# A change to a kernel

A Trainium2 kernel in raw Bass. Each change is traced through the code before it is run; then its result is given, and at the end why.

## The inputs

The reference program's inputs, by name, type and shape:

~~~text
x: float32 [32, 64, 256]
ctx_2048: float32 [32, 64, 256]
mask_BxS2_bf1: bool [32, 64]
L0_xattn_ln1_w: float32 [256]
L0_xattn_ln1_b: float32 [256]
L0_xattn_q_w: float32 [256, 256]
L0_xattn_q_b: float32 [256]
L0_xattn_k_w: float32 [256, 256]
L0_xattn_k_b: float32 [256]
L0_xattn_v_w: float32 [256, 256]
L0_xattn_v_b: float32 [256]
L0_xattn_cproj_w: float32 [256, 256]
L0_xattn_cproj_b: float32 [256]
L0_xattn_ln2_w: float32 [256]
L0_xattn_ln2_b: float32 [256]
L0_xattn_fc_w: float32 [256, 1024]
L0_xattn_fc_b: float32 [1024]
L0_xattn_proj_w: float32 [1024, 256]
L0_xattn_proj_b: float32 [256]
~~~

## The kernel

This version passes the check below. Parts that the changes do not touch are left out, as marked.

~~~python
from contextlib import ExitStack
import numpy as np
import concourse.bass as bass
from concourse import mybir
F32 = mybir.dt.float32
F32R = mybir.dt.float32r
BF16 = mybir.dt.bfloat16
U8 = mybir.dt.uint8
ALU = mybir.AluOpType
ACT = mybir.ActivationFunctionType
AX = mybir.AxisListType
P = 128
B, S, D, H = 32, 64, 256, 16
HD = D // H
INNER = 4 * D
N = B * S
KC = D // P
MB = INNER // P
GT = 256
TT = GT // P
# ... lines 21 to 37 left out
COLS = {"ln1_w": 0, "ln1_b": 2, "q_b": 4, "k_b": 6, "v_b": 8, "ln2_w": 10, "ln2_b": 12, "fc_b": 14,
        "q_b0": 14 + MB, "k_b0": 16 + MB}
N_COLS = 18 + MB
TILE = 32
QUADS = P // TILE
class Group:
    def __init__(self, j, c):
        self.j, self.c = j, c
        self.slot = c % 2
    def count(self, per_group, k=0):
        const = per_group * self.c + k
        if isinstance(self.j, int):
            return 2 * per_group * self.j + const
        return self.j * (2 * per_group) + const
    def loads(self, per_load, before=0):
        const = per_load * (self.c // 2 + 1 - before)
        if isinstance(self.j, int):
            return per_load * self.j + const
        return self.j * per_load + const
    def stacks(self, per_group, before=0):
        return per_group * ((self.c + 1) // 2 - before)
    def start(self):
        return self.count(GT)
def wait(eng, sem, value):
    if isinstance(value, int) and value <= 0:
        return
    eng.wait_ge(sem, value)
def build(nc, x, ctx_t, mask, cols, cproj_b, proj_b, q_w0, k_w0, q_w, k_w, v_w, cproj_w, fc_w, proj_w, out):
# ... lines 66 to 69 left out
    with ExitStack() as stack:
# ... lines 71 to 77 left out
        w_raw = {n: sb(f"w_raw_{n}", [P, KC, D]) for n in names}
        w_hi = {n: sb(f"w_hi_{n}", [P, KC, D], F32R) for n in names}
        w_lo = {n: sb(f"w_lo_{n}", [P, KC, D], F32R) for n in names}
        fc_raw = sb("fc_raw", [P, KC, INNER])
        fc_hi = sb("fc_hi", [P, KC, INNER], F32R)
        fc_lo = sb("fc_lo", [P, KC, INNER], F32R)
# ... lines 84 to 86 left out
        col = sb("col", [P, N_COLS])
        q_bias = sb("q_bias", [P, KC])
# ... lines 89 to 98 left out
        c_bias = sb("c_bias", [P, D])
        cb_rows = sb("cb_rows", [P, D])
# ... lines 101 to 110 left out
        x_in = [sb(f"x_in{s}", [P, TT, D]) for s in range(3)]
        ctx_in = [sb(f"ctx_in{s}", [P, KC, GT]) for s in range(2)]
        ctx_hi = sb("ctx_hi", [P, KC, GT], F32R)
        ctx_lo = sb("ctx_lo", [P, KC, GT], F32R)
# ... lines 115 to 118 left out
        z = sb("z", [P, TT, D])
# ... lines 120 to 129 left out
        xb = [sb(f"xb{s}", [P, TT, D]) for s in range(2)]
# ... lines 131 to 138 left out
        hid = sb("hid", [P, TT, D])
        hb = [sb(f"hb{s}", [P, TT, D]) for s in range(2)]
# ... lines 141 to 144 left out
        z2 = sb("z2", [P, TT, D])
        z2_hi = sb("z2_hi", [P, KC, GT], F32R)
        z2_lo = sb("z2_lo", [P, KC, GT], F32R)
        gelu = fc_raw[:].rearrange("p k (m t) -> p (k m) t", t=GT)
# ... lines 149 to 153 left out
        w_raw["q0"] = lent[:, 1536:2048].rearrange("p (k d) -> p k d", k=KC)
        w_raw["k0"] = lent[:, 2048:2560].rearrange("p (k d) -> p k d", k=KC)
        vb_rep = lent[:, 2560:2816].rearrange("p (k t) -> p k t", k=KC)
        mask0 = lent[:, 2816:3072]
        for i, n in enumerate(("q0", "k0")):
            w_hi[n] = proj_hi[:, KC * i:KC * i + KC, :]
            w_lo[n] = proj_hi[:, KC * (2 + i):KC * (2 + i) + KC, :]
        y = [sb(f"y{s}", [P, TT, D]) for s in range(2)]
        front = psum("front", [P, QUADS, 512])
        bank0 = front[:, 0, :].rearrange("p (k t) -> p k t", k=2)
        bank1 = front[:, 1, :].rearrange("p (k t) -> p k t", k=2)
        scores = front[:, 2:4, :]
        quads = [front[:, 2 - 2 * p:4 - 2 * p, :].rearrange("p a (e c) -> p (a e) c", e=2) for p in range(TT)]
        bank4 = psum("bank4", [P, 2, 256])
        bank5 = psum("bank5", [P, 2, 256])
# ... lines 169 to 175 stand in the diff
        cb_loaded = sem("cb_loaded")
        pb_loaded = sem("pb_loaded")
        mask_loaded = sem("mask_loaded")
        x_loaded = [sem(f"x_loaded{s}") for s in range(3)]
        ctx_loaded = [sem(f"ctx_loaded{s}") for s in range(2)]
        stacked = [sem(f"stacked{s}") for s in range(2)]
# ... lines 182 to 192 left out
        w_high = {n: sem(f"w_high_{n}") for n in ("q", "k", "v", "c", "fc", "proj")}
        w_split = {n: sem(f"w_split_{n}") for n in ("q", "k", "v", "c", "fc", "proj")}
        for n in ("q0", "k0"):
            w_loaded[n], w_high[n], w_split[n] = sem(f"w_loaded_{n}"), sem(f"w_high_{n}"), sem(f"w_split_{n}")
# ... lines 197 to 206 left out
        bias_summed = sem("bias_summed")
        bias_ready = sem("bias_ready")
        k_made = sem("k_made")
        v_made = sem("v_made")
        z_turned = sem("z_turned")
        q_made = sem("q_made")
        scored = sem("scored")
        n_turned = sem("n_turned")
# ... lines 215 to 227 left out
        n_kept = sem("n_kept")
# ... lines 229 to 235 left out
        hid_made = sem("hid_made")
# ... lines 237 to 245 left out
        q_left = sem("q_left")
# ... lines 247 to 253 left out
        ctx_split = sem("ctx_split")
# ... lines 255 to 262 left out
        def ctx_parts(a):
            return (z2_hi, z2_lo) if a.c == 1 else (ctx_hi, ctx_lo)
        def in_tiles(ap):
            return ap.rearrange("p (t w) -> p t w", t=TT)
        def k_bank(a):
            return bank4 if a.c == 1 else bank0
# ... lines 269 to 275 stand in the diff
            return late(g) and g.count(1) == G - 1
        def fc_bank(g, m):
            return (bank5, bank6)[m % 2] if late(g) else (bank4, bank5)[m % 2]
        def mlp_out(g, t):
            if is_last(g) and t:
                return bank7[:, 0, :, :].rearrange("p k t -> p (k t)")
            return (bank4 if late(g) else bank6)[:, t, :]
# ... lines 283 to 291 left out
        def _(sp):
            def stack_mask(g):
                sp.dma_start(k_stack[g.slot][MASK_ROW:MASK_ROW + 1].rearrange("r h t m w -> r h (t m w)"),
                             mask_rows[g.c:g.c + 1].rearrange("r t m w -> r (t m w)").unsqueeze(1)
                             .broadcast_to([1, H // KC, KC * GT])) \
                  .then_inc(stacked[g.slot], 16)
            def stack_parts(g):
                for k in range(PARTS):
                    sp.wait_ge((k_lead, k_second, k_third)[k], g.count(1))
                    sp.wait_ge((q_lead, q_second, q_third)[k], g.count(1))
                    for n in range(SLOTS):
                        if max(K_SLOTS[n], Q_SLOTS[n]) == k:
                            k_at, q_at = K_SLOTS[n], PARTS + Q_SLOTS[n]
                            sp.dma_start(stack_kq[g.slot][n:MASK_ROW:SLOTS]
                                         .rearrange("r h s t m w -> r (h s) (t m w)"),
                                         parts[g.slot][:, k_at:q_at + 1:q_at - k_at]
                                         .rearrange("p s t m w -> p s (t m w)")) \
                              .then_inc(stacked[g.slot], 16)
            def first_step(c, b):
                load_w("k", w_raw["k"], k_w)
                load_w("q", w_raw["q"], q_w)
                load_w("c", w_raw["c"], cproj_w)
                load_row(cb_rows, cproj_b, cb_loaded)
                load_w("fc", fc_raw, fc_w)
# ... lines 316 to 331 left out
            def store(c):
                sp.wait_ge(y_made, c.count(1, 1))
                sp.dma_start(out_rows[:, bass.ds(c.count(TT), TT), :], y[c.slot][:]).then_inc(stored[c.slot], 16)
# ... lines 335 to 342 left out
            def load_x(g):
                wait(sp, z_made, g.count(1, -2))
                wait(sp, xb_made, g.count(1, -2))
                sp.dma_start(x_in[g.c % 3][:], x_rows[:, bass.ds(g.count(TT), TT), :]).then_inc(x_loaded[g.c % 3], 16)
            def load_ctx(g):
                wait(sp, ctx_split, g.count(1, -1))
                sp.dma_start(ctx_in[g.slot][:],
                             ctx_v[:, :, bass.ds(g.start(), GT)]).then_inc(ctx_loaded[g.slot], 16)
            def load_w(name, dst, w):
                sp.dma_start(dst[:], w.rearrange("(k p) n -> p k n", p=P)).then_inc(w_loaded[name], 16)
            def load_row(dst, v, loaded):
                sp.dma_start(dst[:], v.rearrange("(a n) -> a n", a=1).broadcast_to([P, D])).then_inc(loaded, 16)
            load_x(Group(0, 0))
            load_w("q0", w_raw["q0"], q_w0)
            sp.dma_start(col[:], cols[:, :]).then_inc(col_loaded, 16)
            sp.dma_start(mask0_u8[:], mask.rearrange("(a t) -> a t", a=1)[:, 0:GT].broadcast_to([P, GT])) \
              .then_inc(mask0_loaded, 16)
            load_w("v", w_raw["v"], v_w)
# ... lines 361 to 369 left out
            for t in range(TT):
                sp.wait_ge(y_made, last.count(1, 1 + t))
                sp.dma_start(out_rows[:, last.count(TT, t), :], y[last.slot][:, t, :]).then_inc(stored[last.slot], 16)
# ... lines 373 to 375 left out
        def _(pool):
            gp = nc.gpsimd
            gp.memset(ident[:], 0.0).then_inc(idents_zeroed, 1)
            gp.memset(ident_b[:], 0.0).then_inc(idents_zeroed, 1)
            gp.memset(power[:], -0.5)
            gp.memset(one_rows[:], 1.0).then_inc(one_rows_set, 1)
            pool.wait_ge(idents_zeroed, 2)
            for t in (ident, ident_b):
                gp.affine_select(out=t[:], in_=t[:], compare_op=ALU.not_equal, fill=1.0, base=0,
                                 pattern=[[-1, P]], channel_multiplier=1).then_inc(idents_ready, 1)
# ... lines 386 to 393 stand in the diff
                gp.tensor_tensor(rs1[:], ve1[:], power[:], ALU.pow).then_inc(rs1_made, 1)
            def x_and_bias(a):
                pool.wait_ge(x_loaded[a.c % 3], 16 * (a.c // 3 + 1))
                pool.wait_ge(bias_ready, 2)
                wait(pool, hid_made, a.count(2, -2))
                gp.tensor_tensor(xb[a.slot][:], x_in[a.c % 3][:],
                                 c_bias[:].unsqueeze(1).broadcast_to([P, TT, D]), ALU.add).then_inc(xb_made, 1)
            def rest_of_w(name):
                pool.wait_ge(w_high[name], 1)
                gp.tensor_tensor(w_lo[name][:], w_raw[name][:], w_hi[name][:].bitcast(F32),
                                 ALU.subtract).then_inc(w_split[name], 1)
            def third_k(a):
                third(a, "k", k_second, k_third)
            def third_q(a):
                third(a, "q", q_second, q_third)
            def first_step(c, b):
                for n in n0_parts:
                    gp.memset(n[:], 0.0)
                for bd in v_bd:
                    gp.memset(bd[:], 0.0).then_inc(v_zeroed, 1)
                pool.wait_ge(idents_ready, 2)
                pool.wait_ge(v_zeroed, 2)
                for n in n0_parts:
                    gp.memset(n[:, :, 2 * 2 * KC:2 * 2 * KC + 1], 1.0).then_inc(n0_set, 1)
                scale_1(c)
                pool.wait_ge(mask0_loaded, 16)
                gp.tensor_scalar(mask0[:], mask0_u8[:], 1.0, -MASKED, ALU.subtract, ALU.mult).then_inc(mask0_made, 1)
                pool.wait_ge(mask0_made, 1)
                pool.wait_ge(tables_made, 3)
                for w in range(2):
                    gp.tensor_scalar(sel[:, 0, :, w, :], mask0[:].rearrange("p (b k) -> p b k", k=S),
                                     row_of[:, 4 * KC:4 * KC + 1], pair_of[:, w:w + 1], ALU.mult,
                                     ALU.add).then_inc(sel_made, 1)
# ... lines 427 to 440 stand in the diff
                x_and_bias(b)
                pool.wait_ge(w_high["proj"], 1)
                gp.tensor_tensor(proj_lo[:], proj_raw[:], proj_hi[:].bitcast(F32),
                                 ALU.subtract).then_inc(w_split["proj"], 1)
                third_k(a)
                third_q(a)
# ... lines 447 to 451 left out
                rest_of_ctx(Group(0, 3))
                rest_of_o(b, 1)
                row_scale(b, 0)
                row_scale(b, 1)
            def full_step(a, b, c, ahead=True):
                third_k(a)
# ... lines 458 to 464 left out
                if ahead:
                    rest_of_ctx(Group(a.j, a.c + 1))
                rest_of_o(b, 1)
                row_scale(b, 0)
                row_scale(b, 1)
            def last_attention(b, c):
# ... lines 471 to 475 left out
                row_scale(b, 0)
                row_scale(b, 1)
# ... lines 478 to 481 left out
            def third(g, n, second, made):
                pool.wait_ge(second, g.count(1))
                wait(pool, stacked[g.slot], g.stacks(16 * LOADS, before=1))
                gp.tensor_tensor(part[n, 2][g.slot][:], rest[n][:], part[n, 1][g.slot][:],
                                 ALU.subtract).then_inc(made, 1)
            def row_scale(g, p):
                pool.wait_ge(var2_made, g.count(2, p + 1))
                gp.tensor_tensor(rs2[:, p:p + 1], ve2[:, p:p + 1], power[:, 0:1], ALU.pow).then_inc(rs2_made, 1)
            def keep_hidden(g, p):
                pool.wait_ge(hid_made, g.count(2, p + 1))
                if p == 0:
                    wait(pool, y_made, g.count(1, -1))
                pool.wait_ge(pb_loaded, 16)
                gp.tensor_tensor(hb[g.slot][:, p, :], hid[:, p, :], pb_rows[:], ALU.add).then_inc(hb_made, 1)
            def rest_of_o(g, p):
                pool.wait_ge(o_high, g.count(2, p + 1))
                wait(pool, projected, g.count(2, p))
                gp.tensor_tensor(o_lo[:], o[:], o_hi[:].bitcast(F32), ALU.subtract).then_inc(o_split, 1)
            run_steps(pool, first_step, second_step, full_step, last_attention, last_mlp)
        @block.scalar
        def _(act):
            sc = nc.scalar
            def fetch_table(func):
                sc.activation(table_scratch[:], one_rows[0:1, 0:1], func)
            def lead(g, n, made, bank, bias, first):
                act.wait_ge(made, g.count(1, 1))
                wait(act, stacked[g.slot], g.stacks(16 * LOADS, before=1))
# ... lines 509 to 512 left out
            def second(g, n, left, made):
                act.wait_ge(left, g.count(1))
                sc.copy(part[n, 1][g.slot][:], rest[n][:]).then_inc(made, 1)
            def keep_maxima(g, p):
                act.wait_ge(n_turned, g.count(2, p + 1))
                wait(act, n_stacked[p], g.count(16, -16))
                sc.copy(n_t[p][:], n_t_ps1 if g.c == 1 else n_t_ps).then_inc(n_kept, 1)
            def stack_maxima(g, p):
                act.wait_ge(n_kept, g.count(2, p + 1))
# ... lines 522 to 524 left out
            def exp(g, p):
                wait(act, weighed, g.count(2, p - 1))
# ... lines 527 to 531 left out
            def o_lead(g, p):
                act.wait_ge(o_made, g.count(2, p + 1))
                wait(act, projected, g.count(2, p))
                sc.copy(o_hi[:], o[:]).then_inc(o_high, 1)
# ... lines 536 to 543 left out
            def high_of_ctx(a):
                act.wait_ge(ctx_loaded[a.slot], a.loads(16))
# ... lines 546 to 548 left out
            def high_of_z2(c):
# ... lines 550 to 552 left out
                wait(act, fc_made, c.count(4))
                high(z2_hi, bank0, z2_high)
            def keep_v(a, zeroed=False):
# ... lines 556 to 558 left out
                wait(act, weighed, a.count(2, -2))
                for b in range(2):
                    for par in range(2):
                        last = sc.copy(
                            v_bd[a.slot][S * par:S * par + S, :, :, par, :]
# ... lines 564 to 567 left out
            def high_of_z(a):
                act.wait_ge(z_turned, a.count(1, 1))
                wait(act, q_made, a.count(1))
                high(z_hi, q_bank(a), z_high)
            def lead_k(a):
                lead(a, "k", k_made, k_bank(a), col[:, COLS["k_b"]:COLS["k_b"] + KC], k_lead)
            def lead_q(a):
                lead(a, "q", q_made, q_bank(a), q_bias, q_lead)
            def second_k(a):
                second(a, "k", k_left, k_second)
            def second_q(a):
                second(a, "q", q_left, q_second)
# ... lines 580 to 583 left out
            def scaled_high(name, dst, src, scale, chunks=range(KC)):
                for k in chunks:
                    sc.activation(dst[:, k, :], src[:, k, :], ACT.Copy,
                                  scale=col[:, COLS[scale] + k:COLS[scale] + k + 1]).then_inc(w_high[name], 1)
# ... lines 588 to 593 left out
            def keep_q(c):
                act.wait_ge(q_made, c.count(1, 1))
                act.wait_ge(bias_ready, 1)
                for m in range(KC):
                    last = sc.activation(q_f[:, m, :], bank1[:, m, :], ACT.Identity, bias=q_bias0[:, m:m + 1])
                last.then_inc(q_kept, 1)
            def keep_first_maxima(c, p):
                act.wait_ge(n_turned, c.count(2, p + 1))
                sc.copy(n0_t[p][:], n0_ps[p]).then_inc(n_kept, 1)
            def first_exp(c, p):
                wait(act, weighed, c.count(2, p - 1))
                for a in range(2):
                    act.wait_ge(shifted, c.count(4, 2 * p + a + 1))
                    sc.activation(probs[p][:].rearrange("p (m i) b q -> p i m (b q)", m=KC)[:, 2 * a:2 * a + 2, :, :],
                                  quads[p][:, 2 * a:2 * a + 2, :].rearrange("p i (m c) -> p i m c", m=KC),
                                  ACT.Exp, scale=SCALE).then_inc(exped, 1)
            def first_step(c, b):
                act.dma_start(ctx_in[0][:], ctx_v[:, :, 0:GT]).then_inc(ctx_loaded[0], 16)
                act.dma_start(w_raw["k0"], k_w0.rearrange("(k p) n -> p k n", p=P)).then_inc(w_loaded["k0"], 16)
                act.wait_ge(one_rows_set, 1)
                fetch_table(ACT.Exp)
                high_of_ctx(c)
                act.wait_ge(w_loaded["k0"], 16)
                high(w_hi["k0"], w_raw["k0"], w_high["k0"])
                act.wait_ge(w_loaded["q0"], 16)
                act.wait_ge(col_loaded, 16)
                scaled_high("q0", w_hi["q0"], w_raw["q0"], "ln1_w")
                high_of_z(c)
                act.wait_ge(w_loaded["v"], 16)
                high(w_hi["v"], w_raw["v"], w_high["v"])
                half_of_tables()
                keep_q(c)
# ... lines 626 to 654 stand in the diff
                keep_v(b, zeroed=True)
                high_of_z(a)
                act.wait_ge(bias_ready, 3)
                chunk(c, 0)
                act.wait_ge(w_loaded["proj"], 16)
                high(proj_hi, proj_raw, w_high["proj"])
# ... lines 661 to 668 left out
                second_k(a)
# ... lines 670 to 672 left out
                fetch_table(ACT.Exp)
                exp(b, 0)
                exp(b, 1)
                o_lead(b, 0)
                high_of_ctx(Group(0, 3))
                o_lead(b, 1)
# ... lines 679 to 681 left out
            def full_step(a, b, c, ahead=True):
                fetch_table(ACT.Exp)
# ... lines 684 to 688 left out
                second_k(a)
# ... lines 690 to 692 left out
                fetch_table(ACT.Gelu_apprx_tanh)
                chunk(c, 0)
                keep_v(a)
                o_lead(b, 0)
# ... lines 697 to 700 left out
                o_lead(b, 1)
# ... lines 702 to 706 left out
            def last_attention(b, c):
                fetch_table(ACT.Exp)
# ... lines 709 to 713 left out
                fetch_table(ACT.Gelu_apprx_tanh)
                chunk(c, 0)
                o_lead(b, 0)
                chunk(c, 1)
                chunk(c, 2)
                o_lead(b, 1)
# ... lines 720 to 726 left out
        def _(dve):
            ve = nc.vector
            def rest_of_w(name):
                dve.wait_ge(w_high[name], 1)
                ve.tensor_tensor(w_lo[name][:], w_raw[name][:], w_hi[name][:].bitcast(F32),
                                 ALU.subtract).then_inc(w_split[name], 1)
            def rest_of_scaled(name, lo, raw, hi, scale, chunks=range(KC)):
                for k in chunks:
                    dve.wait_ge(w_high[name], k + 1)
                    ve.scalar_tensor_tensor(lo[:, k, :], raw[:, k, :],
                                            col[:, COLS[scale] + k:COLS[scale] + k + 1],
                                            hi[:, k, :].bitcast(F32), ALU.mult,
                                            ALU.subtract).then_inc(w_split[name], 1)
            def first_maxima(c, p):
                dve.wait_ge(scored, c.count(2, p + 1))
                dve.wait_ge(n0_set, 2)
                ve.reduce_max(mx[p][:].rearrange("p (i j) -> p i j", i=QUADS),
                              quads[p].rearrange("p i (j k) -> p i j k", k=S),
                              AX.X).then_inc(maxed, 1)
                dve.wait_ge(maxed, c.count(2, p + 1))
                lead, rest = [n0_parts[p][:, :, 0:2 * 2 * KC].rearrange("p i (j w) -> p i j w", w=2)[:, :, :, w]
                              for w in range(2)]
                m = mx[p][:].rearrange("p (i j) -> p i j", i=QUADS)
                ve.tensor_scalar(lead, m, -1.0, None, ALU.mult).then_inc(n_lead, 1)
                dve.wait_ge(n_lead, c.count(2, p + 1))
                ve.scalar_tensor_tensor(rest, m, -1.0, lead, ALU.mult, ALU.subtract).then_inc(n_split, 1)
            def carry_wait():
                ve.memset(wait_carrier[:], 0.0)
            def maxima(g, p):
# ... lines 756 to 759 left out
                wait(dve, n_turned, g.count(2, p - 1))
# ... lines 761 to 764 left out
                ve.scalar_tensor_tensor(rest, m, -1.0, lead, ALU.mult, ALU.subtract).then_inc(n_split, 1)
            def hidden(g, p):
                dve.wait_ge(projected, g.count(2, p + 1))
                dve.wait_ge(xb_made, g.count(1, 1))
                wait(dve, hb_made, g.count(2, p - 1))
                ve.tensor_tensor(hid[:, p, :], hid_bank(g, p), xb[g.slot][:, p, :], ALU.add).then_inc(hid_made, 1)
                dve.wait_ge(hid_made, g.count(2, p + 1))
                ve.bn_stats(st2[:, p, :], hid[:, p, :]).then_inc(st2_made, 1)
            def variance2(g, p):
# ... lines 774 to 777 left out
                ve.tensor_scalar(ve2[:, p:p + 1], mv2[:, p, 1:2], EPS, None, ALU.add).then_inc(var2_made, 1)
            def normal2(g, p):
                dve.wait_ge(rs2_made, g.count(2, p + 1))
                wait(dve, z2_turned, g.count(1))
                ve.tensor_scalar(z2[:, p, :], hid[:, p, :], mv2[:, p, 0:1], rs2[:, p:p + 1],
                                 ALU.subtract, ALU.mult).then_inc(z2_made, 1)
            def left(g, n, lead, bank, bias, second, rest_made):
                dve.wait_ge(lead, g.count(1))
                wait(dve, second, g.count(1, -1))
# ... lines 787 to 790 left out
            def outputs(g, p):
                dve.wait_ge(weighed, g.count(2, p + 1))
                ve.reciprocal(recip[:], bank7[:, 1, :, :]).then_inc(recip_made, 1)
                dve.wait_ge(recip_made, g.count(2, p + 1))
                wait(dve, o_split, g.count(2, p))
                ve.tensor_tensor(o[:], bank7[:, 0, :, :], recip[:], ALU.mult).then_inc(o_made, 1)
            def output(c):
                dve.wait_ge(mlp_made, c.count(1, 1))
                dve.wait_ge(hb_made, c.count(2, 2))
                wait(dve, stored[c.slot], c.loads(16, before=1))
                bank = bank4 if late(c) else bank6
                ve.tensor_tensor(y[c.slot][:], bank[:], hb[c.slot][:], ALU.add).then_inc(y_made, 1)
            def parts_of(g, m):
                dve.wait_ge(gelued, g.count(4, m + 1))
                wait(dve, mlp_made, g.count(1))
                ve.tensor_copy(g_hi[:, 2 * m:2 * m + 2, :], gelu[:, 2 * m:2 * m + 2, :]).then_inc(g_high, 1)
                dve.wait_ge(g_high, g.count(4, m + 1))
                ve.tensor_tensor(g_lo[:, 2 * m:2 * m + 2, :], gelu[:, 2 * m:2 * m + 2, :],
                                 g_hi[:, 2 * m:2 * m + 2, :].bitcast(F32), ALU.subtract).then_inc(g_split, 1)
            def stats1(a):
                dve.wait_ge(x_loaded[a.c % 3], 16 * (a.c // 3 + 1))
                for t in range(TT):
                    last = ve.bn_stats(st1[:, t, :], x_in[a.c % 3][:, t, :])
                last.then_inc(st1_made, 1)
            def variance1(a):
                dve.wait_ge(st1_made, a.count(1, 1))
                carry_wait()
                for t in range(TT):
                    last = ve.bn_aggr(mv1[:, t, :], st1[:, t, :])
                last.then_inc(mv1_made, 1)
                dve.wait_ge(mv1_made, a.count(1, 1))
                ve.tensor_scalar(ve1[:], mv1[:, :, 1], EPS, None, ALU.add).then_inc(var1_made, 1)
            def normal1(a):
                dve.wait_ge(rs1_made, a.count(1, 1))
                wait(dve, z_turned, a.count(1))
                for t in range(TT):
                    last = ve.tensor_scalar(z[:, t, :], x_in[a.c % 3][:, t, :], mv1[:, t, 0:1], rs1[:, t:t + 1],
                                            ALU.subtract, ALU.mult)
                last.then_inc(z_made, 1)
            def left_k(a):
                left(a, "k", k_lead, k_bank(a), col[:, COLS["k_b"]:COLS["k_b"] + KC], k_third, k_left)
            def left_q(a):
                left(a, "q", q_lead, q_bank(a), q_bias, q_third, q_left)
            def rest_of_z(a):
                dve.wait_ge(z_high, a.count(1, 1))
                wait(dve, q_made, a.count(1))
                ve.tensor_tensor(z_lo[:], q_bank(a)[:], z_hi[:].bitcast(F32), ALU.subtract).then_inc(z_split, 1)
            def rest_of_ctx(a):
                hi, lo = ctx_parts(a)
                dve.wait_ge(ctx_high, a.count(1, 1))
                ve.tensor_tensor(lo[:], ctx_in[a.slot][:], hi[:].bitcast(F32), ALU.subtract).then_inc(ctx_split, 1)
            def rest_of_z2(c):
                dve.wait_ge(z2_high, c.count(1, 1))
                wait(dve, fc_made, c.count(4))
                ve.tensor_tensor(z2_lo[:], bank0[:], z2_hi[:].bitcast(F32), ALU.subtract).then_inc(z2_split, 1)
            def first_step(c, b):
# ... lines 847 to 851 left out
                ve.tensor_reduce(row_of[:], ident[:].rearrange("p (i r) -> p r i", r=TILE), AX.X,
                                 ALU.add).then_inc(row_of_made, 1)
                dve.wait_ge(row_of_made, 1)
                ve.tensor_reduce(pair_of[:], row_of[:, 0:4 * KC].rearrange("p (j w) -> p j w", w=2), AX.X,
                                 ALU.add).then_inc(tables_made, 1)
                ve.tensor_reduce(even_odd[:], row_of[:].rearrange("p (w d) -> p w d", w=2), AX.X,
                                 ALU.add).then_inc(tables_made, 1)
                ve.tensor_copy(sel_ones[:], row_of[:, 4 * KC:4 * KC + 1].broadcast_to([P, S])).then_inc(tables_made, 1)
                stats1(c)
                variance1(c)
                rest_of_ctx(c)
                normal1(c)
                rest_of_w("k0")
                rest_of_scaled("q0", w_lo["q0"], w_raw["q0"], w_hi["q0"], "ln1_w")
                rest_of_z(c)
                dve.wait_ge(tables_made, 3)
                dve.wait_ge(bias_summed, 1)
                ve.tensor_tensor(q_bias0[:], bank7[:, 0, 0, 0:KC], col[:, COLS["q_b0"]:COLS["q_b0"] + KC],
                                 ALU.add).then_inc(bias_ready, 1)
                dve.wait_ge(k_made, c.count(1, 1))
                for m in range(KC):
                    for w in range(2):
                        last = ve.tensor_scalar(k_bd[:, m, :, w, :], bank0[:, m, :].rearrange("p (b k) -> p b k", k=S),
                                                col[:, COLS["k_b0"] + m:COLS["k_b0"] + m + 1], even_odd[:, w:w + 1],
                                                ALU.add, ALU.mult)
                last.then_inc(k_spread, 1)
                ve.tensor_copy(vb_rep[:], col[:, COLS["v_b"]:COLS["v_b"] + KC].unsqueeze(2)
                               .broadcast_to([P, KC, P])).then_inc(vb_repeated, 1)
# ... lines 880 to 915 stand in the diff
                                 ALU.add).then_inc(bias_ready, 1)
                maxima(b, 0)
                parts_of(c, 0)
                rest_of_z(a)
                maxima(b, 1)
                left_k(a)
                parts_of(c, 1)
                left_q(a)
                parts_of(c, 2)
                stats1(Group(0, 3))
                variance1(Group(0, 3))
# ... lines 927 to 938 left out
            def full_step(a, b, c, ahead=True):
                normal2(c, 0)
                left_k(a)
                normal2(c, 1)
                left_q(a)
                rest_of_z2(c)
                if ahead:
                    stats1(Group(a.j, a.c + 1))
                    variance1(Group(a.j, a.c + 1))
# ... lines 948 to 981 left out
            def last_mlp(c):
# ... lines 983 to 986 left out
                dve.wait_ge(stored[c.slot], c.loads(16, before=1))
                for t in range(TT):
                    dve.wait_ge(mlp_made, c.count(1, 1 + t))
                    dve.wait_ge(hb_made, c.count(2, 1 + t))
                    ve.tensor_tensor(y[c.slot][:, t, :], mlp_out(c, t), hb[c.slot][:, t, :],
                                     ALU.add).then_inc(y_made, 1)
            run_steps(dve, first_step, second_step, full_step, last_attention, last_mlp)
        @block.tensor
        def _(pe):
            mm = nc.tensor.matmul
# ... lines 997 to 1027 left out
            def turn_first_maxima(c, p):
                pe.wait_ge(n_split, c.count(2, p + 1))
                mm(n0_ps[p], n0_parts[p][:].rearrange("p i r -> p (i r)"), ident_b[:], start=True, stop=True,
                   skip_group_check=True).then_inc(n_turned, 1)
            def first_shift(c, p):
                pe.wait_ge(n_kept, c.count(2, p + 1))
                pe.wait_ge(maxed, c.count(2, p + 1))
                for e in range(2):
                    if e:
                        pe.wait_ge(half_shifted, 2 * p + 2)
                    for m in range(KC):
                        for b in range(2):
                            rows = slice(P * p + S * b, P * p + S * b + S)
                            for a in range(2):
                                quad = slice(TILE * (2 * a + e), TILE * (2 * a + e) + TILE)
                                at = quads[p][:, 2 * a + e, P * m + S * b:P * m + S * b + S]
                                mm(at, k_bd[quad, m, 2 * p + b, :, :].rearrange("p w k -> p (w k)"), q_f[quad, m, rows],
                                   start=True, stop=False, skip_group_check=True)
                                last = mm(at, sel[quad, m, 2 * p + b, :, :].rearrange("p w k -> p (w k)"),
                                          n0_t[p][quad, S * b:S * b + S], start=False, stop=True, skip_group_check=True)
                                if m == KC - 1 and b == 1:
                                    last.then_inc(shifted if e else half_shifted, 1)
# ... lines 1050 to 1054 left out
            def score(g, p):
                if p == 0:
                    wait(pe, exped, g.count(4))
                else:
                    pe.wait_ge(maxed, g.count(2, 1))
                q, k = q_stack[g.slot], k_stack[g.slot]
                for h in range(H):
                    for b in range(2):
                        rows = slice(S * b, S * b + S)
                        last = mm(scores[S * b:S * b + S, h // 8, S * (h % 8):S * (h % 8) + S],
# ... lines 1065 to 1068 left out
            def turn_maxima(g, p):
                pe.wait_ge(n_split, g.count(2, p + 1))
                if p:
                    pe.wait_ge(n_kept, g.count(2, 1))
                if g.c == 1:
                    pe.wait_ge(o_made, 2)
                for m in range(KC):
                    last = mm((n_t_ps1 if g.c == 1 else n_t_ps)[:, P * m:P * m + P], n_parts[p][:, m, :, :].rearrange("p k h -> p (k h)"), ident_b[:],
                              start=(m == 0), stop=True, skip_group_check=True)
                last.then_inc(n_turned, 1)
            def shift(g, p):
                q, k = q_stack[g.slot], k_stack[g.slot]
# ... lines 1081 to 1085 left out
                for s in range(2):
                    for i in range(4):
                        for b in range(2):
                            rows = slice(S * b, S * b + S)
                            for par in range(2):
                                h = 2 * (4 * s + i) + par
                                last = mm(scores[S * par:S * par + S, s, P * i + S * b:P * i + S * b + S],
# ... lines 1093 to 1097 left out
            def weigh(g, p):
                pe.wait_ge(exped, g.count(4, 2 * p + 2))
                wait(pe, o_made, g.count(2, p))
                for half in range(KC):
                    for b in range(2):
                        cols_b = slice(S * b, S * b + S)
                        for kind in range(2):
                            for i in range(4):
                                hp = 4 * half + i
                                w = ones_bd[:] if kind else v_bd[g.slot][:, 2 * p + b, hp, :, :]
                                last = mm(bank7[32 * i:32 * i + 32, kind, half, cols_b],
                                          w.rearrange("p w d -> p (w d)"), probs[p][:, hp, b, :],
                                          start=True, stop=True, skip_group_check=True)
# ... lines 1111 to 1120 stand in the diff
                                      w_lo["c"][:, k, :], k == 0, k == KC - 1)
                last.then_inc(projected, 1)
            def fc_chunk(g, m):
                bank = fc_bank(g, m)
                for h in range(2):
                    cols_m = slice(P * (2 * m + h), P * (2 * m + h) + P)
                    for k in range(KC):
                        last = three_pass(bank[:, h, :], fc_hi[:, k, cols_m], fc_lo[:, k, cols_m],
                                          z2_hi[:, k, :], z2_lo[:, k, :], h == 0 and k == 0, k == KC - 1)
                last.then_inc(fc_made, 1)
            def make_k(a):
                pe.wait_ge(ctx_split, a.count(1, 1))
                wait(pe, z2_split, a.count(1, -2))
                if a.c == 2:
                    pe.wait_ge(exped, 4)
                by_feature(k_bank(a), "k" if a.c else "k0", *ctx_parts(a)).then_inc(k_made, 1)
            def make_v(a, t):
                if t == 0:
                    if 0 < a.c < 3:
                        pe.wait_ge(v_kept, a.count(1))
                    wait(pe, y_made, a.count(1, -2))
                rows = slice(P * t, P * t + P)
                hi, lo = ctx_parts(a)
                for k in range(KC):
                    last = three_pass(bank6[:, t, :], hi[:, k, rows], lo[:, k, rows],
                                      w_hi["v"][:, k, :], w_lo["v"][:, k, :], t == 0 and k == 0, k == KC - 1)
                if t == TT - 1:
                    last.then_inc(v_made, 1)
            def turn_z(a):
                pe.wait_ge(z_made, a.count(1, 1))
                if a.c == 2:
                    pe.wait_ge(exped, 4)
                elif a.c > 2:
                    pe.wait_ge(hid_made, a.count(2, -3))
                turn(q_bank(a), z).then_inc(z_turned, 1)
# ... lines 1156 to 1161 left out
            def column_sums(out_cols, w_name_raw, vec, blocks):
                for m in blocks:
                    for k in range(KC):
                        last = mm(out_cols[:, m:m + 1], w_name_raw[:, k, P * m:P * m + P],
                                  col[:, COLS[vec] + k:COLS[vec] + k + 1],
                                  start=(m == 0 and k == 0), stop=(k == KC - 1), skip_group_check=True)
                return last
            def keep_clock(out_ap, n):
                for _ in range(n):
                    mm(out_ap, ident_b[:], ident_b[:], start=True, stop=True, skip_group_check=True)
            def first_step(c, b):
                pe.wait_ge(idents_ready, 2)
                keep_clock(scores[:, 0, 0:P], 40)
                pe.wait_ge(col_loaded, 16)
                pe.wait_ge(w_loaded["q0"], 16)
                column_sums(bank7[:, 0, 0, 0:KC], w_raw["q0"], "ln1_b", range(KC)).then_inc(bias_summed, 1)
                turn_z(c)
                keep_clock(scores[:, 0, 0:P], 4)
                pe.wait_ge(w_split["k0"], 1)
                make_k(c)
                pe.wait_ge(w_split["q0"], KC)
# ... lines 1183 to 1223 stand in the diff
            def mlp(g, m, t):
                rows = slice(P * t, P * t + P)
                for k in (2 * m, 2 * m + 1):
                    last = three_pass(mlp_out(g, t), g_hi[:, k, rows], g_lo[:, k, rows],
                                      proj_hi[:, k, :], proj_lo[:, k, :],
                                      k == 0 and (t == 0 or is_last(g)), k == MB - 1)
# ... lines 1230 to 1236 left out
            def second_step(a, b, c):
                pe.wait_ge(exped, 4)
                turn_z2(c)
                column_sums(bank4[:, 1, 0:MB], fc_raw, "ln2_b", range(MB // 2, MB)).then_inc(bias_summed, 1)
                pe.wait_ge(z2_split, c.count(1, 1))
                pe.wait_ge(w_split["fc"], KC)
                pe.wait_ge(bias_ready, 3)
# ... lines 1244 to 1252 stand in the diff
                turn_maxima(b, 0)
                pe.wait_ge(gelued, c.count(4, 1))
                fc_chunk(c, 2)
                make_q(a)
                turn_maxima(b, 1)
                pe.wait_ge(gelued, c.count(4, 2))
                fc_chunk(c, 3)
                make_v(a, 0)
                make_v(a, 1)
                shift(b, 0)
                pe.wait_ge(v_kept, a.count(1, 1))
                pe.wait_ge(w_split["proj"], 1)
# ... lines 1265 to 1267 left out
                weigh(b, 0)
                mlp_chunks(c, (2,))
                weigh(b, 1)
                project(b, 0, a)
# ... lines 1272 to 1274 left out
                project(b, 1, a)
                turn_maxima(a, 0)
                score(a, 1)
                turn_z(Group(0, 3))
            def full_step(a, b, c, ahead=True):
# ... lines 1280 to 1283 left out
                make_v(a, 0)
                pe.wait_ge(k_left, a.count(1))
                turn_z2(c)
                make_v(a, 1)
# ... lines 1288 to 1290 left out
                weigh(b, 0)
                pe.wait_ge(hid_made, c.count(2, 2))
# ... lines 1293 to 1295 left out
                weigh(b, 1)
                pe.wait_ge(gelued, c.count(4, 2))
                fc_chunk(c, 3)
                project(b, 0, a)
# ... lines 1300 to 1304 left out
                project(b, 1, a)
# ... lines 1306 to 1308 left out
                if ahead:
                    turn_z(Group(a.j, a.c + 1))
                mlp_chunks(c, (3,)).then_inc(mlp_made, 1)
            def last_attention(b, c):
                turn_maxima(b, 1)
                shift(b, 0)
                keep_clock(bank7[:, 0, 0, :], 20)
# ... lines 1316 to 1377 left out
~~~

## The check

Each version is built for the chip and then run in the instruction-level simulator with its race detector on. The run must end, and the outputs must be finite and agree with the reference within bounds. A version can fail by a data race, a semaphore race, a deadlock, NaN or inf, wrong values, a read of memory that it has not written, or a refusal by the build. The simulator fills memory that was never written with NaN and refuses most reads of bytes that still belong to an earlier tile.

## Change 1, to the kernel above

~~~diff
--- before.py
+++ after.py
@@ -169,7 +169,7 @@
         bank6 = psum("bank6", [P, 2, 256])
         bank7 = psum("bank7", [P, 2, KC, P])
         n_t_ps = bank4[0:N_PARTS * H // KC, 0, 0:KC * P]
-        n0_ps = [bank5[:, 0, 0:P], bank4[:, 0, 0:P]]
+        n0_ps = [bank5[:, 0, P * p:P * p + P] for p in range(TT)]
         n_t_ps1 = bank7[0:N_PARTS * H // KC, 1, :, :].rearrange("p k t -> p (k t)")
         w_loaded = {n: sem(f"w_loaded_{n}") for n in ("q", "k", "v", "c", "fc", "proj")}
         col_loaded = sem("col_loaded")
@@ -269,7 +269,7 @@
         def q_bank(a):
             return bank5 if a.c == 1 else bank1
         def hid_bank(g, p):
-            return bank5[:, p, :] if g.c == 0 else (bank1, bank5)[p][:, 0, :]
+            return scores[:, p, 0:D] if g.c == 0 else (bank1, bank5)[p][:, 0, :]
         def late(g):
             return isinstance(g.j, int) and g.count(1) >= G - 2
         def is_last(g):
@@ -386,8 +386,8 @@
             def rest_of_ctx(a):
                 pool.wait_ge(ctx_loaded[a.slot], a.loads(16))
                 pool.wait_ge(ctx_high, a.count(1, 1))
-                gp.tensor_tensor(ctx_lo[:], ctx_in[a.slot][:], ctx_hi[:].bitcast(F32),
-                                 ALU.subtract).then_inc(ctx_split, 1)
+                hi, lo = ctx_parts(a)
+                gp.tensor_tensor(lo[:], ctx_in[a.slot][:], hi[:].bitcast(F32), ALU.subtract).then_inc(ctx_split, 1)
             def scale_1(a):
                 pool.wait_ge(var1_made, a.count(1, 1))
                 wait(pool, z_made, a.count(1))
@@ -427,14 +427,15 @@
                 rest_of_w("v")
                 scale_1(b)
                 rest_of_w("k")
+                rest_of_ctx(b)
+                rest_of_w("c")
                 x_and_bias(c)
-                rest_of_w("c")
                 rest_of_o(c, 0)
-                third_k(b)
                 rest_of_o(c, 1)
                 row_scale(c, 0)
+                third_k(b)
+                row_scale(c, 1)
                 third_q(b)
-                row_scale(c, 1)
                 scale_1(Group(0, 2))
             def second_step(a, b, c):
                 rest_of_ctx(a)
@@ -626,29 +627,29 @@
                 act.wait_ge(w_loaded["k"], 16)
                 high(w_hi["k"], w_raw["k"], w_high["k"])
                 high_of_ctx(b)
-                act.wait_ge(w_loaded["fc"], 16)
-                scaled_high("fc", fc_hi, fc_raw, "ln2_w", (0,))
+                act.wait_ge(w_loaded["q"], 16)
+                scaled_high("q", w_hi["q"], w_raw["q"], "ln1_w")
                 keep_first_maxima(c, 0)
                 keep_v(c, zeroed=True)
-                act.wait_ge(w_loaded["q"], 16)
-                scaled_high("q", w_hi["q"], w_raw["q"], "ln1_w")
                 keep_first_maxima(c, 1)
                 first_exp(c, 0)
                 act.wait_ge(w_loaded["c"], 16)
                 high(w_hi["c"], w_raw["c"], w_high["c"])
+                act.wait_ge(w_loaded["fc"], 16)
+                scaled_high("fc", fc_hi, fc_raw, "ln2_w", (0,))
+                first_exp(c, 1)
                 high_of_z(b)
-                first_exp(c, 1)
+                o_lead(c, 0)
                 lead_k(b)
-                o_lead(c, 0)
+                scaled_high("fc", fc_hi, fc_raw, "ln2_w", (1,))
                 act.wait_ge(bias_ready, 2)
                 lead_q(b)
-                scaled_high("fc", fc_hi, fc_raw, "ln2_w", (1,))
-                second_k(b)
+                o_lead(c, 1)
                 for s in range(2):
                     set_stack(s)
-                o_lead(c, 1)
+                second_k(b)
+                fetch_table(ACT.Gelu_apprx_tanh)
                 second_q(b)
-                fetch_table(ACT.Gelu_apprx_tanh)
             def second_step(a, b, c):
                 high_of_z2(c)
                 high_of_ctx(a)
@@ -880,36 +881,34 @@
                 stats1(b)
                 variance1(b)
                 first_maxima(c, 0)
+                first_maxima(c, 1)
                 normal1(b)
                 rest_of_scaled("q", w_lo["q"], w_raw["q"], w_hi["q"], "ln1_w")
-                first_maxima(c, 1)
-                rest_of_ctx(b)
-                dve.wait_ge(bias_summed, 2)
-                ve.tensor_tensor(q_bias[:], bank7[:, 1, 0, 0:KC], col[:, COLS["q_b"]:COLS["q_b"] + KC], ALU.add)
-                dve.wait_ge(cb_loaded, 16)
-                ve.tensor_tensor(c_bias[:], bank7[:, 0, :, :].rearrange("p k t -> p (k t)"), cb_rows[:],
-                                 ALU.add).then_inc(bias_ready, 1)
                 rest_of_scaled("fc", fc_lo, fc_raw, fc_hi, "ln2_w", (0,))
                 dve.wait_ge(mask_loaded, 16)
                 ve.tensor_scalar(mask_rows[:], mask_u8[:].rearrange("g (t w) -> g t w", t=TT).unsqueeze(2)
                                  .broadcast_to([G, TT, KC, P]), 1.0, -MASKED, ALU.subtract,
                                  ALU.mult).then_inc(mask_ready, 1)
                 outputs(c, 0)
+                dve.wait_ge(bias_summed, 2)
+                ve.tensor_tensor(q_bias[:], bank4[:, 0, 0:KC], col[:, COLS["q_b"]:COLS["q_b"] + KC], ALU.add)
+                dve.wait_ge(cb_loaded, 16)
+                ve.tensor_tensor(c_bias[:], bank4[:, 1, :], cb_rows[:], ALU.add).then_inc(bias_ready, 1)
                 rest_of_z(b)
-                left_k(b)
                 outputs(c, 1)
-                left_q(b)
                 hidden(c, 0)
                 variance2(c, 0)
+                left_k(b)
                 hidden(c, 1)
                 variance2(c, 1)
-                stats1(Group(0, 2))
-                variance1(Group(0, 2))
+                rest_of_scaled("fc", fc_lo, fc_raw, fc_hi, "ln2_w", (1,))
             def second_step(a, b, c):
                 normal2(c, 0)
                 normal2(c, 1)
-                rest_of_scaled("fc", fc_lo, fc_raw, fc_hi, "ln2_w", (1,))
+                left_q(b)
                 rest_of_z2(c)
+                stats1(a)
+                variance1(a)
                 normal1(a)
                 dve.wait_ge(bias_summed, 3)
                 ve.tensor_tensor(fc_bias[:], bank4[:, 1, 0:MB], col[:, COLS["fc_b"]:COLS["fc_b"] + MB],
@@ -1111,10 +1110,7 @@
                 last.then_inc(weighed, 1)
             def project(g, p, g_next):
                 pe.wait_ge(o_split, g.count(2, p + 1))
-                if g.c == 0:
-                    pe.wait_ge(q_left, 1)
-                    wait(pe, hid_made, p)
-                elif p == 0 and g_next is not None:
+                if g.c and p == 0 and g_next is not None:
                     pe.wait_ge(q_left, g_next.count(1))
                 for k in range(KC):
                     last = three_pass(hid_bank(g, p), o_hi[:, k, :], o_lo[:, k, :], w_hi["c"][:, k, :],
@@ -1183,41 +1179,40 @@
                 make_q(c)
                 pe.wait_ge(w_split["v"], 1)
                 make_v(c, 0)
-                make_v(c, 1)
                 first_score(c, 0)
                 first_score(c, 1)
+                make_v(c, 1)
+                turn_first_maxima(c, 0)
+                first_shift(c, 0)
+                turn_first_maxima(c, 1)
                 pe.wait_ge(w_loaded["q"], 16)
+                column_sums(bank4[:, 0, 0:KC], w_raw["q"], "ln1_b", range(KC))
                 pe.wait_ge(w_loaded["c"], 16)
                 pe.wait_ge(vb_repeated, 1)
-                pe.wait_ge(bias_ready, 1)
-                column_sums(bank7[:, 1, 0, 0:KC], w_raw["q"], "ln1_b", range(KC))
                 for k in range(KC):
-                    last = mm(bank7[:, 0, :, :].rearrange("p k t -> p (k t)"), vb_rep[:, k, :], w_raw["c"][:, k, :],
+                    last = mm(bank4[:, 1, :], vb_rep[:, k, :], w_raw["c"][:, k, :],
                               start=(k == 0), stop=(k == KC - 1), skip_group_check=True)
                 last.then_inc(bias_summed, 1)
-                turn_first_maxima(c, 0)
-                first_shift(c, 0)
-                turn_z(b)
-                turn_first_maxima(c, 1)
                 pe.wait_ge(v_kept, 1)
                 pe.wait_ge(ones_ready, 2)
-                pe.wait_ge(bias_ready, 2)
+                pe.wait_ge(bias_ready, 1)
+                turn_z(b)
                 weigh(c, 0)
                 first_shift(c, 1)
                 pe.wait_ge(w_split["k"], 1)
-                pe.wait_ge(n_kept, 2)
+                weigh(c, 1)
+                pe.wait_ge(bias_ready, 2)
                 make_k(b)
-                weigh(c, 1)
+                pe.wait_ge(w_split["c"], 1)
+                project(c, 0, b)
                 pe.wait_ge(w_split["q"], KC)
                 make_q(b)
-                pe.wait_ge(w_split["c"], 1)
-                project(c, 0, b)
                 make_v(b, 0)
                 make_v(b, 1)
+                project(c, 1, b)
                 pe.wait_ge(w_loaded["fc"], 16)
                 pe.wait_ge(k_left, 1)
                 column_sums(bank4[:, 1, 0:MB], fc_raw, "ln2_b", range(MB // 2))
-                project(c, 1, b)
             def stacked_score(g):
                 pe.wait_ge(stacked[g.slot], g.stacks(16 * LOADS))
                 score(g, 0)
@@ -1244,9 +1239,9 @@
                 fc_chunk(c, 0)
                 pe.wait_ge(stacks_set[0], 16)
                 pe.wait_ge(stacks_set[1], 16)
+                pe.wait_ge(hid_made, c.count(2, 2))
                 stacked_score(b)
                 turn_z(a)
-                pe.wait_ge(hid_made, c.count(2, 2))
                 fc_chunk(c, 1)
                 make_k(a)
                 score(b, 1)
~~~

### Trace

1. Diff, in order.
   - `n0_ps`: both halves move into bank5, columns 0:128 and 128:256 of half 0. Slot 1 was bank4.
   - `hid_bank` for g.c == 0: bank5 becomes `scores[:, p, 0:D]`, which is front banks 2 and 3.
   - Pool `rest_of_ctx` uses `ctx_parts(a)`, so group 1 goes to z2_hi/z2_lo.
   - Pool first_step: `rest_of_ctx(b)` is added, and x_and_bias, third_k and row_scale are reordered.
   - Scalar first_step: the q, fc, exp, lead and second calls are reordered.
   - Vector: `first_maxima(c, 1)` is earlier, `rest_of_ctx(b)` is gone, the bias sums are read from bank4, left_q(b) moves to second_step, and stats1/variance1 of group 2 move there too.
   - `project`: the g.c == 0 waits on q_left and hid_made are gone.
   - Tensor first_step: bias sums go to bank4, turn_z(b) moves behind turn_first_maxima(c, 1), and the waits `n_kept, 2` and the old bias_ready pair change.
   - Tensor second_step: the wait on hid_made 2 moves ahead of stacked_score(b).

2. n0_ps, slot 0. PE writes bank5[:, 0, 0:128] in turn_first_maxima(c, 0) (n_turned = 1). Scalar copies it in keep_first_maxima(c, 0) (n_kept = 1). Does turn_first_maxima(c, 1) collide with that read in the same bank? first_shift(c, 0) stands between them on PE, with `pe.wait_ge(n_kept, c.count(2, p + 1))` = 1. That wait orders the copy before the second turn.

3. n0_ps, slot 1. PE writes bank5[:, 0, 128:256] and n_turned becomes 2. Scalar reads it in `sc.copy(n0_t[p][:], n0_ps[p])`, which brings n_kept to 2. What is the next PE write to bank5? `q_bank(a)` returns bank5 for a.c == 1, so it is `turn(q_bank(a), z)` in turn_z(b). It fills both chunks of [P, 2, 256], the columns of slot 1 among them.

4. Which waits lie on PE between turn_first_maxima(c, 1) and turn_z(b)?
   - w_loaded["q"] and w_loaded["c"] are DMA loads.
   - vb_repeated and bias_ready >= 1 come from Vector, before first_maxima(c, 0).
   - v_kept >= 1 comes from keep_v(c), which Scalar issues before keep_first_maxima(c, 1).
   - ones_ready >= 2 has its increments in left-out lines. It guards ones_bd, a constant. The printed Scalar list between keep_first_maxima(c, 1) and first_exp(c, 0) holds no such increment.
   - Inside turn_z(b), z_made >= 2 applies, while both branches on a.c (2 and > 2) are skipped for c = 1.

5. Could z_made >= 2 carry the order through another engine? Vector runs first_maxima(c, 0), first_maxima(c, 1), then normal1(b). first_maxima waits for scored, n0_set, maxed and n_lead. normal1(b) waits for rs1_made 2 and z_turned 1. rs1_made 2 comes from Pool scale_1(b), which waits for var1_made and z_made 1. None of these waits for n_kept 2 or anything Scalar does after the copy. So z_made can reach 2 with keep_first_maxima(c, 1) still pending.

6. Where does PE first wait on n_kept >= 2? In first_shift(c, 1), after turn_z(b) and weigh(c, 0). weigh(c, 0) waits for exped 2, which would imply the copy, but it too follows turn_z(b). In the old order turn_z(b) stood before turn_first_maxima(c, 1), slot 1 was in bank4, and `pe.wait_ge(n_kept, 2)` guarded make_k(b). Now PE may overwrite bank5 while Scalar reads it. The Trainium skill's PSUM page says two engines on the same bank and quadrant at once raise a collision, even at disjoint columns; here the bytes overlap too. Scalar's copy waits only for n_turned 2, which precedes turn_z(b) and does not bound its own end. The access pair is unordered.

7. Bias sums in bank4. column_sums finishes, then the vb_rep product opens with start=True in the same bank. That clears bits, not data, and the q sums are complete. Vector reads both, then bias_ready = 2. PE waits for 2 before make_k(b), which rewrites bank4. Ordered.

8. hid_bank in scores. quads[0] is front banks 2:4. weigh(c, 0) waited for exped 2, so the exp readers are done before project(c, 0). Next writer: stacked_score(b), now behind hid_made 2. The dropped q_left wait protected bank5, which project no longer uses for c = 0. Also ordered.

9. left_q(b) in second_step reads bank5. fc_chunk(c, 1) writes bank5 after PE waited for z2_split 1, whose producer rest_of_z2(c) follows left_q(b) on Vector; left_q's rest is finished no later than its own completion in that queue chain, since k/q waits and the in-order Vector stream put it earlier. No fault is seen here.

10. Deadlock tour.
    - Vector outputs(c, 0) needs weigh(c, 0), which needs exped 2; PE does not need bias_ready 2 before it.
    - Pool x_and_bias(c) needs bias_ready 2, after its ctx and c work; o_lead(c, 0) needs o_made 1, then rest_of_o gives o_split 1 for project(c, 0).
    - make_q(b) needs z_split 2, which Vector makes after the bias sums.
    - Pool third_q(b) needs q_second, hence left_q(b), hence normal2(c, 1), hence row_scale(c, 1), which stands before third_q.
    - scale_1(Group(0, 2)) needs variance1(a) behind rest_of_z2(c), whose chain through turn_z2 and high_of_z2 needs nothing later from Pool.
    No cycle appears.

11. Pool rest_of_ctx(b): z2_hi and z2_lo are SBUF, high_of_ctx(b) raises ctx_high to 2, and ctx_split reaches 2 for make_k(b). The operands are legal for Pool.

12. Weighing: the bank5 write by turn_z(b) against Scalar's copy in keep_first_maxima(c, 1) has no ordering wait in the printed lines, and it is met in the first step. The other moves close. The forecast is a data race reported on bank5, before any value comparison.

Verdict before the run: it fails with a data race (chance of passing: 6 in 100).

### Result

The version failed with a data race.

~~~text
PsumBankConflict: PSUM bank conflict (core 0): Activation READ(bank5) and the earlier PE WRITE(bank5) both use PSUM bank 5, partitions 0-31, and nothing orders them: the earlier instruction is PE instruction #196 and engine Activation is only synchronized with PE instructions through #186.
Prior Instruction I-2112 :  PE Matmult out=[dt.float32@bank5_set+384:[[512, 128], [1, 128]]] in=[dt.float32@ident_set:[[128, 128], [1, 128]], dt.float32@z_set+384:[[512, 128], [1, 128]]] start_tensor_calc=True stop_tensor_calc=True is_transpose=True tile_size=(128, 128) tile_position=(0, 0)  update:S[z_turned]++1
Current Instruction I-538 : ACT TensorCopy wait:S[n_turned]>=2 out=[dt.bfloat16@n0_t1_set:[[128, 128], [1, 128]]] in=[dt.float32@bank5_set+128:[[512, 128], [1, 128]]]  update:S[n_kept]++1
~~~

## Trying a fix

Step 6 already found this fault. Scalar's read at `bank5_set+128` is slot 1 of `n0_ps`; Scalar knows PE only through #186. PE #196, writing `bank5_set+384`, is a transpose of `turn_z(b)` in that bank. PE must wait for `n_kept` 2 before that turn.

~~~diff
--- before.py
+++ after.py
@@ -1197,4 +1197,5 @@
                 pe.wait_ge(ones_ready, 2)
                 pe.wait_ge(bias_ready, 1)
+                pe.wait_ge(n_kept, 2)
                 turn_z(b)
                 weigh(c, 0)
~~~

The second copy raises `n_kept` to 2, so every transpose of `turn_z(b)` follows the read. Scalar reaches that copy after `keep_v(c)` and needs only `n_turned` 2, already issued by PE, so the wait closes no cycle. No count or allocation changes. The remaining risk is a second fault in the many moved calls, above all the reuse of bank4, `scores` and `z2_lo`; their printed waits appear to order them. Chance of passing: 83 in 100.

The patched version passed the check.

The run confirms that `pe.wait_ge(n_kept, 2)` before `turn_z(b)` removes the conflict and that no other fault stops the check; the patched version was not run on a chip. The patch cures the fault and keeps every move of the change. It gives up only the overlap of `turn_z(b)` with Scalar's second maxima copy.

## Why change 1 failed

The rule that decides the case, in the message and on the Trainium skill's PSUM page, is ordering per bank and quadrant, not per byte. Before the change, slot 1 lay in bank4, `turn_z(b)` preceded the second turn, and `pe.wait_ge(n_kept, 2)` stood before `make_k(b)` wrote bank4. By that page, if the two accesses overlapped in time, a chip would raise PSUM_COLLISION and the read could be wrong (not run). PE #196 writes other columns than the copy reads, but `turn_z(b)` as a whole also writes the bytes of slot 1. So even without an overlap in time, the copy could read z where it should read the maxima.

The trace in hindsight. The cause was reached as it is. Steps 3 to 6 decided it, and they hold. Step 4 rested on left-out lines for `ones_ready`, and the waits of `make_q` in step 10 are not printed either. Step 9 leaned on Vector's queue order and spoke loosely of it. The patched version keeps every other move of the change, so the check found no fault in the bias sums in bank4, `hid_bank` in `scores`, the new place of `left_q(b)` or the order that step 10 toured for deadlocks. The trace named no second fault, and none showed.

To carry over. When a PSUM result moves into a bank and quadrant that another matmul or transpose later writes, or the two swap order, list the waits before that later write and check that one implies the reader's completion, not just the producer's.
